# A change to a kernel

A Trainium2 kernel in raw Bass. Each change is traced through the code before it is run; then its result is given, and at the end why.

## The inputs

From the reference program:

~~~python
kernel_name = 'mk_gps_d1_gnn_r8_bff6d9'
~~~

The reference program's inputs, by name, type and shape:

~~~text
x: float32 [384, 1024]
src: int32 [12288]
dst: int32 [12288]
edge_type_5: int32 [12288]
L0_gnn_edge_type_weights: float32 [4]
L0_gnn_wq: float32 [1024, 1024]
L0_gnn_bq: float32 [1024]
L0_gnn_wk: float32 [1024, 1024]
L0_gnn_bk: float32 [1024]
L0_gnn_wv: float32 [1024, 1024]
L0_gnn_bv: float32 [1024]
L0_gnn_wiq: float32 [1024, 1024]
L0_gnn_biq: float32 [1024]
L0_gnn_wik: float32 [1024, 1024]
L0_gnn_bik: float32 [1024]
L0_gnn_wiv: float32 [1024, 1024]
L0_gnn_biv: float32 [1024]
L0_gnn_wo: float32 [1024, 1024]
L0_gnn_bo: float32 [1024]
L0_mix_Wq: float32 [1024, 1024]
L0_mix_bq: float32 [1024]
L0_mix_Wk: float32 [1024, 1024]
L0_mix_bk: float32 [1024]
L0_mix_Wv: float32 [1024, 1024]
L0_mix_bv: float32 [1024]
L0_mix_Wo: float32 [1024, 1024]
L0_mix_bo: float32 [1024]
L0_ffn_base_W: float32 [1024, 1024]
L0_ffn_base_b: float32 [1024]
L0_ffn_disc_mu: float32 [8, 1024]
L0_ffn_disc_sigma: float32 [8, 1024]
L0_ffn_down_W: float32 [8, 1024, 64]
L0_ffn_down_b: float32 [8, 64]
L0_ffn_up_W: float32 [8, 64, 1024]
L0_ffn_up_b: float32 [8, 1024]
L0_ffn_conv_W: float32 [8, 1024, 1024]
L0_ffn_conv_b: float32 [8, 1024]
~~~

## The kernel

This version passes the check below. Parts that the changes do not touch are left out, as marked.

~~~python
from contextlib import ExitStack
import concourse.bass as bass
from concourse import mybir
F32 = mybir.dt.float32
F32R = mybir.dt.float32r
I32 = mybir.dt.int32
U32 = mybir.dt.uint32
ALU = mybir.AluOpType
ACT = mybir.ActivationFunctionType
X = mybir.AxisListType.X
ds = bass.ds
P = 128
N = 384
D = 1024
NT = N // P
KB = D // P
HD = 64
HALF = 512
# ... lines 19 to 25 left out
EXPERTS = 8
R = 64
# ... lines 28 to 30 left out
SLOTS = 3
A_BASE = [4 * m for m in range(4)]
JOBS = 40
def slot_use(r):
    return r % SLOTS, (16, 16, 0)[r % SLOTS] + r // SLOTS
V2_JOBS = ((0, 1, 2, 3), (5, 6, 7, 8))
K2_FIRST = 4
# ... lines 38 to 54 stand in the diff
    with ExitStack() as ctx:
        def sb(name, shape, dt):
            return ctx.enter_context(nc.sbuf_tensor(name, shape, dt))
        def sem(name):
            return ctx.enter_context(nc.semaphore(name))
        key_dram = nc.dram_tensor("key_dram", [CH, P], F32, kind="Internal").ap()
        tables = [nc.dram_tensor(f"table{g}", [N * N, 1], F32, kind="Internal").ap() for g in range(STREAMS)]
        raw = [sb(f"raw{s}", [P, D], F32) for s in range(SLOTS)]
        w_hi = [sb(f"w_hi{s}", [P, D], F32R) for s in range(SLOTS)]
        w_lo = [sb(f"w_lo{s}", [P, D], F32R) for s in range(SLOTS)]
        xT = [sb(f"xT_{c}", [P, KB, N], F32R) for c in ("hi", "lo")]
        T0 = [sb(f"T0_{c}", [P, KB, N], F32R) for c in ("hi", "lo")]
        T1 = [sb(f"T1_{c}", [P, KB, N], F32R) for c in ("hi", "lo")]
        T2 = [sb(f"T2_{c}", [P, KB, N], F32R) for c in ("hi", "lo")]
        Q2 = sb("Q2", [P, KB, N], F32)
        V2 = sb("V2", [P, KB, N], F32)
        mask = sb("mask", [P, NT, N], F32)
        U = sb("U", [P, 6 * D], F32)
        x_rows = U[:, 0:NT * D].rearrange("p (t d) -> p t d", t=NT)
# ... lines 74 to 87 left out
        probT = [sb(f"probT_{c}", [P, NT, N], F32R) for c in ("hi", "lo")]
# ... lines 89 to 93 left out
        ones_f32 = cst[:, C_ONE:C_ONE + P]
# ... lines 95 to 109 left out
        where = sb("where", [P, CH], I32)
        stats = sb("stats", [P, NT, 2, 6], F32)
        mv = sb("mv", [P, NT, 2], F32)
        rstd = sb("rstd", [P, 4, NT], F32)
        smax = sb("smax", [P, 2, NT], F32)
# ... lines 115 to 122 stand in the diff
        conv_row = k2f[:, 0:D]
        raw_down = k2f[:, D:D + KB * R].rearrange("p (k r) -> p k r", k=KB)
        raw_up = k2f[:, D + 512:D + 512 + KB * R].rearrange("p (k r) -> p k r", k=KB)
        raw_upb = k2f[:, 2 * D:2 * D + KB]
        raw_downb = k2f[:, 2 * D + 8:2 * D + 9]
        h_low = k2f[:, 2 * D + 16:2 * D + 16 + N]
# ... lines 129 to 149 stand in the diff
        edges_in = sem("edges_in")
        x_in = [sem(f"x_in{t}") for t in range(NT)]
# ... lines 152 to 156 left out
        norm_step = sem("norm_step")
# ... lines 158 to 176 left out
        vs_ready = sem("vs_ready")
# ... lines 178 to 182 left out
        score_read = sem("score_read")
# ... lines 184 to 187 left out
        prob_turned = sem("prob_turned")
        pT_hi = sem("pT_hi")
        pT_ready = sem("pT_ready")
        pv_done = sem("pv_done")
# ... lines 192 to 194 left out
        ol_ready = sem("ol_ready")
# ... lines 196 to 199 left out
        feat_ready = sem("feat_ready")
# ... lines 201 to 204 left out
        ml_ready = sem("ml_ready")
        rows_in = sem("rows_in")
        xr_in = sem("xr_in")
        res_ready = sem("res_ready")
        c_done = sem("c_done")
        x2_ready = sem("x2_ready")
        x2n_ready = sem("x2n_ready")
        x2n_mid = sem("x2n_mid")
        x2_turned = sem("x2_turned")
        x2_hi = sem("x2_hi")
# ... lines 215 to 220 stand in the diff
        small_in = sem("small_in")
        convb_in = sem("convb_in")
# ... lines 223 to 226 left out
        aug_zero = sem("aug_zero")
# ... lines 228 to 231 left out
        hT_ready = sem("hT_ready")
        pc_hi = sem("pc_hi")
        pc_ready = sem("pc_ready")
# ... lines 235 to 239 left out
        def _(sp):
            def load_weights(slot, use, src):
                sp.wait_ge(lo_ready[slot], use + 1)
                sp.dma_start(raw[slot][:], src).then_inc(w_in[slot], 16)
            for t in range(NT):
                sp.dma_start(x_rows[:, t, :], x[t * P:(t + 1) * P, :]).then_inc(x_in[t], 16)
            for m in range(4):
                with sp.Fori(0, KB // 2) as i:
# ... lines 248 to 250 left out
                    for s in range(2):
                        sp.wait_ge(key_out, 16)
                        sp.wait_ge(xt_done, NT)
                        sp.wait_ge(where_ready, i * 2 + (8 * m + s + 1))
                        sp.dma_start(key_row[:, s, :],
                                     key_dram[ds(i * 2 * CJ + CJ * (8 * m + s), CJ), :]
                                     .rearrange("c e -> (c e)").partition_broadcast(P)
# ... lines 258 to 265 stand in the diff
            sp.dma_start(raw_up, upT[ds(expert, 1)].rearrange("a p k r -> (a p) k r")).then_inc(small_in, 16)
# ... lines 267 to 277 stand in the diff
                    sp.wait_ge(y_ready, half * NT + t + 1)
                    sp.dma_start(out[t * P:(t + 1) * P, c], x_rows[:, t, c]).then_inc(stored, 16)
            sp.wait_ge(stored, 16 * 2 * NT)
        @block.gpsimd
        def _(pool):
            def split_lo(slot, use):
# ... lines 284 to 290 stand in the diff
                pool.memset(tiny[:, n:n + 1], 0.0).then_inc(s, k)
            pool.memset(Q2[:, 0:2 * NT, :], ABSENT).then_inc(blanked, 1)
# ... lines 293 to 305 left out
            for g, into in enumerate([mask[:]] + later):
                pool.wait_ge(scattered[g], 16 * (DEEP + 1))
# ... lines 308 to 319 stand in the diff
                act.wait_ge(w_in[slot], use * 16 + 16)
                act.wait_ge(w_used[slot], use + 1)
                act.activation(w_hi[slot][:], raw[slot][:], ACT.Copy).then_inc(hi_ready[slot], 1)
            def guess_rstd(n):
                t = n % NT
                act.wait_ge(var_ready, n + 1)
# ... lines 326 to 340 stand in the diff
            act.dma_start(erow_i, edge_rows).then_inc(edges_in, 16)
            act.dma_start(ecol_i, edge_cols).then_inc(edges_in, 16)
            act.dma_start(bias[:], bias_cols).then_inc(const_in, 16)
            act.dma_start(disc_in[:], disc).then_inc(const_in, 16)
            norm_rows(0, xn_mid)
            split_hi(0, 0)
            for t in range(NT):
                act.wait_ge(xt_turned, t + 1)
                src, r = turned(t)
                act.activation(xT[0][:, :, r], src, ACT.Copy).then_inc(xt_hi, 1)
# ... lines 351 to 355 left out
            for m in range(4):
# ... lines 357 to 360 left out
                with act.Fori(0, KB // 2) as i:
                    for s in range(2):
                        split_hi(1 - s, A_BASE[m] + i + s)
                        act.wait_ge(w_used[s], A_BASE[m] + i + 2)
# ... lines 365 to 372 left out
            def v2_out(half):
                slot, use = slot_use(V2_JOBS[half][3])
# ... lines 375 to 378 left out
            def k2_hi(j, r):
                slot, use = slot_use(r)
# ... lines 381 to 396 left out
            def pair(j):
                rk, rq, rm, rv = pair_jobs(j)
                last = j == KB - 1
# ... lines 400 to 409 left out
                def square(dst, bank, n, r):
                    slot, use = slot_use(r)
                    act.wait_ge(w_used[slot], use + 2)
                    act.activation(dst, PS[:, bank, 0:N], ACT.Square,
                                   bias=bias[:, n * KB + j:n * KB + j + 1]).then_inc(sq_done, 1)
                if j:
                    act.wait_ge(pv_done, 2 * j)
                act.activation(vs[:, :, :, 0:HD],
                               v2_rows[:, :, j * P:(j + 1) * P].rearrange("p t (h d) -> p t h d", h=2),
                               ACT.Copy).then_inc(vh_ready, 1)
# ... lines 420 to 431 left out
                if j:
                    out_hi(j - 1)
                    act.wait_ge(feat_ready, j)
                square(sq_q, 1, 6, rq)
# ... lines 436 to 441 stand in the diff
                act.activation(sq_q, sq_q, ACT.Exp, scale=-0.5).then_inc(feat_exp, 1)
# ... lines 443 to 448 stand in the diff
                    act.wait_ge(ml_ready, j)
                act.activation(mix_v, PS[:, 1, 0:N], ACT.Identity,
                               bias=bias[:, 8 * KB + j:8 * KB + j + 1]).then_inc(mixv_ready, 1)
            def pv_copy(j, h):
                act.wait_ge(pv_done, j * 2 + (h + 1))
                rows_in_psum = slice(64 * (1 - h), 64 * (1 - h) + 64)
                act.activation(pv_low[64 * h:64 * h + 64, :], PS[rows_in_psum, 7, 0:N],
                               ACT.Copy).then_inc(pv_copied, 1)
            def mix_hi(j):
                act.wait_ge(mix_ready, j + 2)
                act.activation(T2[0][:, j, :], mix_v, ACT.Copy).then_inc(mh_ready, 1)
            def out_hi(j):
                act.wait_ge(o_summed, j * 2 + 3)
                act.activation(T0[0][:, j, :], attn_o, ACT.Copy).then_inc(oh_ready, 1)
            for j in range(KB):
                pair(j)
# ... lines 465 to 493 stand in the diff
            def step(ins):
# ... lines 495 to 504 stand in the diff
            def row_norm(which, t, done):
                v, y, z, m = (rstd[:, c, t:t + 1] for c in range(4))
                dve.wait_ge(rstd_guess, NT * which + t + 1)
                step(dve.reciprocal(y, y))
                step(dve.tensor_tensor(z, y, y, ALU.mult))
                step(dve.tensor_tensor(z, z, v, ALU.mult))
                step(dve.tensor_scalar(z, z, -0.5, 1.5, ALU.mult, ALU.add))
# ... lines 512 to 531 stand in the diff
            dve.wait_ge(prep, 1)
            dve.tensor_tensor(ew_t[:, 0:4], ew_t[:, 0:4], ew[:], ALU.min).then_inc(prep, 1)
            dve.tensor_scalar(ew_t[:, 4:8], ew[:], 0.0, None, ALU.max).then_inc(prep, 1)
            def split_weights(slot, use):
                dve.wait_ge(hi_ready[slot], use + 1)
                dve.tensor_tensor(w_lo[slot][:], raw[slot][:], w_hi[slot][:].bitcast(F32),
                                  ALU.subtract).then_inc(lo_ready[slot], 1)
# ... lines 539 to 542 left out
            dve.scalar_tensor_tensor(out=erow[:, 0:P], in0=erow[:, 0:P], scalar=float(N), in1=erow[:, P:2 * P],
                                     op0=ALU.mult, op1=ALU.add).then_inc(key_calc, 1)
            for t in range(NT):
                dve.wait_ge(xt_hi, t + 1)
                src, r = turned(t)
                dve.tensor_tensor(xT[1][:, :, r], src, xT[0][:, :, r].bitcast(F32),
                                  ALU.subtract).then_inc(xt_done, 1)
            split_weights(0, 0)
            dve.wait_ge(aprep, 2)
            dve.tensor_tensor(ew[:], ew_t[:, 0:4], ew_t[:, 4:8], ALU.add).then_inc(prep, 1)
# ... lines 553 to 555 left out
            dve.scalar_tensor_tensor(out=ekey[:], in0=src_c, scalar=float(N), in1=dst_c,
                                     op0=ALU.mult, op1=ALU.add).then_inc(prep, 1)
# ... lines 558 to 574 left out
            def two_jobs(m, i):
                dst = [T0, T1, T2, None][m]
                splits_before = 8 * m
                for s in range(2):
# ... lines 579 to 581 left out
                    for c in range(CJ):
                        if c:
                            dve.wait_ge(dup_ready, job * CJ + c)
                        dve.scalar_tensor_tensor(
                            out=key_junk, in0=key_row[:, s, c * P:(c + 1) * P],
                            scalar=ekey[:, ds(ch0 + c, 1)], in1=tri, op0=ALU.is_equal, op1=ALU.mult,
                            accum_out=dup[:, ds(ch0 + c, 1)]).then_inc(dup_ready, 1)
# ... lines 589 to 641 left out
            def pv_sum(j, h):
                r = slice(64 * h, 64 * h + 64)
                dve.wait_ge(pv_copied, j * 2 + (h + 1))
                dve.scalar_tensor_tensor(out=attn_o[r, :], in0=PS[r, 7, 0:N],
                                         scalar=bias[r, 5 * KB + j:5 * KB + j + 1], in1=pv_low[r, :],
                                         op0=ALU.add, op1=ALU.add).then_inc(o_summed, 1)
            def mix_lo(j):
                dve.wait_ge(mh_ready, j + 1)
                dve.tensor_tensor(T2[1][:, j, :], mix_v, T2[0][:, j, :].bitcast(F32),
                                  ALU.subtract).then_inc(ml_ready, 1)
            def out_lo(j):
                dve.wait_ge(oh_ready, j + 1)
                dve.tensor_tensor(T0[1][:, j, :], attn_o, T0[0][:, j, :].bitcast(F32),
                                  ALU.subtract).then_inc(ol_ready, 1)
            def pair(j):
                last = j == KB - 1
                ahead = [slot_use(9 + 4 * j + n) for n in range(1, 5)]
# ... lines 659 to 665 stand in the diff
                    dve.wait_ge(score_read, j * 6 + (3 * h + 4))
                    dve.tensor_scalar(nmax[:, h, :], smax[:, h, :], -SCALE, None, ALU.mult).then_inc(nmax_ready, 1)
# ... lines 668 to 674 left out
                def turned_lo(h):
                    for t in range(NT):
                        dve.wait_ge(pT_hi, j * 6 + (3 * h + t + 1))
                        dve.tensor_tensor(probT[1][:, t, :], PS[:, TURN_BANKS[h][t], 0:N],
                                          probT[0][:, t, :].bitcast(F32), ALU.subtract).then_inc(pT_ready, 1)
# ... lines 680 to 691 left out
                dve.tensor_tensor(vs[:, :, :, HD:P],
                                  v2_rows[:, :, j * P:(j + 1) * P].rearrange("p t (h d) -> p t h d", h=2),
                                  vs[:, :, :, 0:HD].bitcast(F32), ALU.subtract).then_inc(vs_ready, 1)
# ... lines 695 to 701 left out
                dve.tensor_tensor(sq_q, sq_q, sq_k, ALU.add).then_inc(sq_summed, 1)
# ... lines 703 to 705 left out
                dve.tensor_tensor(feat[1], sq_q, feat[0].bitcast(F32), ALU.subtract).then_inc(feat_ready, 1)
# ... lines 707 to 710 left out
            for j in range(KB):
                pair(j)
# ... lines 713 to 761 stand in the diff
                                         moments[:, 1, k:k + 1]).then_inc(moment_done, 1)
            ls = [0]
            def lstep(ins):
# ... lines 765 to 771 stand in the diff
            m1 = moments[:, 3:4, :].broadcast_to([P, EXPERTS, KB])
            lstep(dve.tensor_tensor(dterm[:, 3], dterm[:, 0], m2, ALU.mult))
            lstep(dve.tensor_tensor(dterm[:, 4], dterm[:, 1], m1, ALU.mult))
            lstep(dve.tensor_tensor(dterm[:, 3], dterm[:, 3], dterm[:, 4], ALU.add))
            lstep(dve.tensor_tensor(dterm[:, 3], dterm[:, 3], dterm[:, 2], ALU.add))
            lstep(dve.tensor_reduce(loss[:, 0, :], dterm[:, 3], X, ALU.add))
            dve.wait_ge(loss_sum, 1)
            lstep(dve.tensor_copy(loss[:, 1, :], PS[:, 7, 0:EXPERTS]))
            lstep(dve.tensor_reduce(loss[:, 2, 0:1], loss[:, 1, :], X, ALU.min))
            lstep(dve.tensor_scalar(loss[:, 3, :], loss[:, 1, :], loss[:, 2, 0:1], 100.0, ALU.is_gt, ALU.mult))
            lstep(dve.tensor_tensor(loss[:, 3, :], loss[:, 3, :], eidx, ALU.add))
# ... lines 783 to 791 stand in the diff
            dve.wait_ge(down_hi, 1)
            dve.tensor_tensor(wd[:, :, R:P], raw_down, wd[:, :, 0:R].bitcast(F32), ALU.subtract).then_inc(down_ready, 1)
            dve.wait_ge(aug_hi, 2)
# ... lines 795 to 824 stand in the diff
                    dve.wait_ge(y_done, half * NT + t + 1)
                    dve.tensor_tensor(x_rows[:, t, c], PS[:, E_BANKS[half][t], :], x_rows[:, t, c],
# ... lines 827 to 839 stand in the diff
                o = PS[:, bank, 0:N]
                pe.wait_ge(hi_ready[slot], use + 1)
                for k in range(KB):
                    wh = w_hi[slot][:, k * P:(k + 1) * P]
                    pe.matmul(o, wh, src[0][:, k, :], start=(k == 0), stop=False)
                    pe.matmul(o, wh, src[1][:, k, :], start=False, stop=False)
                pe.wait_ge(lo_ready[slot], use + 2)
                for k in range(KB):
                    wl = w_lo[slot][:, k * P:(k + 1) * P]
                    last = pe.matmul(o, wl, src[0][:, k, :], start=False, stop=(k == KB - 1))
                last.then_inc(w_used[slot], 1)
# ... lines 851 to 853 left out
            def row_block(slot, use, src, banks, kp, first, final=False):
                pe.wait_ge(hi_ready[slot], use + 1)
                for part in range(2):
                    for k2 in range(2):
                        for t in range(NT):
                            rows_of(banks[t], src, w_hi, part, slot, kp, k2, t,
                                    first and part == 0 and k2 == 0, False)
                pe.wait_ge(lo_ready[slot], use + 2)
                for k2 in range(2):
# ... lines 863 to 884 stand in the diff
            pe.wait_ge(xn_mid, 1)
            turn(1, xt_turned)
            pe.wait_ge(xn_ready, 2)
            turn(2, xt_turned)
            pe.wait_ge(xt_done, NT)
            for m in range(4):
                src = [xT, xT, xT, T0][m]
# ... lines 892 to 903 left out
            def scores(j):
                pe.wait_ge(ql_ready, j + 1)
                pe.wait_ge(kl_ready, j + 1)
                for t in range(NT):
# ... lines 908 to 911 left out
                    for n, (qc, kc) in enumerate(((0, 0), (1, 0), (0, 1))):
                        for h in range(2):
                            own = slice(64 * h, 64 * h + 64)
                            last = pe.matmul(PS[:, SCORE_BANKS[h][t], 0:N], q_part[qc][own, t * P:(t + 1) * P],
# ... lines 916 to 918 left out
            def turn_probs(j, h):
                pe.wait_ge(prob_ready, j * 6 + (3 * h + 3))
                for m in range(NT):
                    for t in range(NT):
                        last = pe.transpose(PS[:, TURN_BANKS[h][m], t * P:(t + 1) * P],
                                            prob[:, h, t, m * P:(m + 1) * P], ident)
                    last.then_inc(prob_turned, 1)
            def pv(j, h):
                pe.wait_ge(pT_ready, j * 6 + (3 * h + 3))
                pe.wait_ge(o_summed, j * 2 + (h + 1))
                for m in range(NT):
                    for part in range(2):
                        last = pe.matmul(PS[:, 7, 0:N], vs[:, m, h, :], probT[part][:, m, :],
# ... lines 932 to 939 left out
            for j in range(KB):
                rk, rq, rm, rv = pair_jobs(j)
# ... lines 942 to 950 left out
                pe.wait_ge(score_read, j * 6 + 7)
# ... lines 952 to 960 left out
                pe.wait_ge(vs_ready, j + 1)
                pv(j, 0)
                turn_probs(j, 1)
                if last_pair:
                    pe.wait_ge(mixv_ready, KB + 1)
                    pe.wait_ge(ml_ready, 2)
                    row_block(*C_USES[0], T2, [PS[:, b, :] for b in C_BANKS[0]], 0, True)
                else:
                    pe.wait_ge(sq_done, 2 * j + 1)
                    column_job(*slot_use(rv), xT, 1)
                pe.wait_ge(sq_done, 2 * j + 2)
                coefficients(j)
                pv(j, 1)
# ... lines 974 to 1012 stand in the diff
                for t in range(NT):
                    r = slice(t * P, (t + 1) * P)
                    o = PS[:, E_BANKS[half][t], :]
                    pe.matmul(o, hT[0][:, r], pc[0][:, c], start=False, stop=False)
                    pe.matmul(o, hT[1][:, r], pc[0][:, c], start=False, stop=False)
                    pe.matmul(o, hT[0][:, r], pc[1][:, c], start=False, stop=True).then_inc(y_done, 1)
            def x_down():
                pe.wait_ge(down_ready, 1)
                for k in range(KB):
                    for part in range(2):
# ... lines 1023 to 1039 stand in the diff
                for k2 in range(2):
                    for part in range(2):
                        pe.matmul(o, aug[part][:, 2 * kp + k2, :], w_hi[s][:, k2 * HALF:(k2 + 1) * HALF],
                                  start=(kp == 0 and k2 == 0 and part == 0), stop=False)
                pe.wait_ge(lo_ready[s], use + 2)
                for k2 in range(2):
# ... lines 1046 to 1051 stand in the diff
def halves(w):
    return w.reshape(4, 2, P, 2, HALF).transpose(3, 0, 2, 1, 4).reshape(8, P, D)
def kernel(**inputs):
# ... lines 1055 to 1058 left out
    first = [columns(a["gnn_" + n].T) for n in ("wq", "wk", "wv", "wiq")]
    v2, k2 = halves(a["gnn_wiv"].T), columns(a["gnn_wik"].T)
# ... lines 1061 to 1066 left out
    weights = np.concatenate(first + pairs + outs + [halves(a["ffn_base_W"].T)])
    conv = np.concatenate([halves(a["ffn_conv_W"][e].T) for e in range(EXPERTS)])
# ... lines 1069 to 1104 left out
~~~

## The check

Each version is built for the chip and then run in the instruction-level simulator with its race detector on. The run must end, and the outputs must be finite and agree with the reference within bounds. A version can fail by a data race, a semaphore race, a deadlock, NaN or inf, wrong values, a read of memory that it has not written, or a refusal by the build. The simulator fills memory that was never written with NaN and refuses most reads of bytes that still belong to an earlier tile. The race detector takes semaphore waits and drains, with what follows from them, as order. Queue order serves between TensorE's matmuls and transposes, except in the row-tile case below; on another engine it does not order a compute instruction's write after an earlier compute instruction's read, whatever the distance. It also counts as data races, when nothing orders them, two engines on one PSUM bank and 32-partition quadrant, reads included; two matmuls from different row tiles of one tiling mode into one bank and quadrant; and two Pool instructions in which different Q7 cores both read or both write the same 16 partitions, the cores being counted from each operand's start partition. A wait on an engine's compute instruction covers its earlier compute instructions. Most reads of SBUF or PSUM bytes last written under another tensor's name are refused, padding included.

## Change 1, to the kernel above

~~~diff
--- before.py
+++ after.py
@@ -38,17 +38,19 @@
 def pair_jobs(j):
     first = 9 + 4 * j
     return first, first + (j < KB - 1), first + 1 + (j < KB - 1), first + 2 + (j < KB - 1)
-TAIL = [slot_use(JOBS + b) for b in range(32)]
-E_AT = [16, 17, 18, 19, 20, 21, 22, 26]
-V_AT = [23, 24, 25, 27, 28, 29, 30, 31]
-DVE_SPLITS = (25, 28, 30, 31)
-C_USES, E_USES, V_USES = TAIL[:16], [TAIL[i] for i in E_AT], [TAIL[i] for i in V_AT]
+TAIL = [slot_use(JOBS + b) for b in range(23)]
+SPARE = 4
+C_USES = TAIL[:16]
+E_USES = [(SLOTS + n, 0) for n in range(SPARE)] + TAIL[16:20]
+V_USES = [(SLOTS + n, 1) for n in range(SPARE)] + TAIL[20:23] + [(SLOTS, 2)]
+POOL_V = (0, 2, 4, 6)
 SCORE_BANKS = ((2, 3, 4), (5, 6, 2))
 TURN_BANKS = ((2, 3, 4), (5, 6, 2))
 V2_BANKS = ((2, 3, 4), (5, 6, 7))
 C_BANKS = ((3, 4, 1), (0, 5, 2))
-E_BANKS = ((4, 5, 3), (0, 1, 2))
-LN_BANKS = (6, 0, 2)
+E_BANKS = ((3, 2, 6), (0, 4, 5))
+V_BANKS = (1, 7)
+LN_BANKS = ((6, 0, 2), (6, 4, 0))
 C_ID, C_TRI, C_ONES, C_EIDX, C_ONE, C_ALL = 0, 128, 256, 384, 392, 520
 def gps_layer(nc, x, out, weights, conv, down, upT, up_b, down_b, conv_b, disc, bias_cols,
               rows, edge_weights, edge_rows, edge_cols, consts):
@@ -115,8 +117,13 @@
         nmax = sb("nmax", [P, 2, NT], F32)
         ssum = sb("ssum", [P, 2, NT], F32)
         rsum = sb("rsum", [P, 2, NT], F32)
-        tiny = sb("tiny", [P, 24], F32)
+        tiny = sb("tiny", [P, 32], F32)
         PS = ctx.enter_context(nc.psum_tensor("PS", [P, 8, HALF], F32))
+        raw += [V2[:].rearrange("p k n -> p (k n)")[:, n * D:(n + 1) * D] for n in range(3)]
+        raw += [mask[:].rearrange("p t n -> p (t n)")[:, 0:D]]
+        for part, k_tile, p_tile in ((w_hi, T1[0], probT[0]), (w_lo, T1[1], probT[1])):
+            part += [k_tile[:].rearrange("p k n -> p (k n)")[:, n * D:(n + 1) * D] for n in range(3)]
+            part += [p_tile[:].rearrange("p t n -> p (t n)")[:, 0:D]]
         row_bo = Q2[:].rearrange("p k n -> p (k n)")[:, 0:3 * D].rearrange("p (r d) -> p r d", r=3)
         k2f = U[:, NT * D:2 * NT * D]
         blank = [Q2[:, g * NT:(g + 1) * NT, :] for g in range(2)]
@@ -129,21 +136,22 @@
         h_sum = k2f[:, 2 * D + 400:2 * D + 400 + N]
         xn_T = V2[:]
         sq_junk = k2f[:, 2 * D + 16:2 * D + 16 + N]
+        sq_junk_act = k2f[:, 2 * D + 400:2 * D + 400 + N]
         t0h = T0[0][:].rearrange("p k n -> p (k n)")
         t0l = T0[1][:].rearrange("p k n -> p (k n)")
         wd = t0h[:, 0:KB * P].rearrange("p (k m) -> p k m", k=KB)
         hT = [t0h[:, D:D + N], t0h[:, D + N:D + 2 * N]]
         aug = [t0l[:, c * D:(c + 1) * D].rearrange("p (k m) -> p k m", k=KB) for c in range(2)]
-        pc = [T1[c][:].rearrange("p k n -> p (k n)")[:, 0:D] for c in range(2)]
+        pc = [T2[c][:].rearrange("p k n -> p (k n)")[:, 0:D] for c in range(2)]
         disc_in = sb("disc_in", [P, 2, EXPERTS, KB], F32)
         dterm = sb("dterm", [P, 5, EXPERTS, KB], F32)
         moments = sb("moments", [P, 4, KB], F32)
         loss = sb("loss", [P, 5, EXPERTS], F32)
         pick_i = sb("pick_i", [P, 1], I32)
-        w_in = [sem(f"w_in{s}") for s in range(SLOTS)]
-        hi_ready = [sem(f"hi_ready{s}") for s in range(SLOTS)]
-        lo_ready = [sem(f"lo_ready{s}") for s in range(SLOTS)]
-        w_used = [sem(f"w_used{s}") for s in range(SLOTS)]
+        w_in = [sem(f"w_in{s}") for s in range(SLOTS + SPARE)]
+        hi_ready = [sem(f"hi_ready{s}") for s in range(SLOTS + SPARE)]
+        lo_ready = [sem(f"lo_ready{s}") for s in range(SLOTS + SPARE)]
+        w_used = [sem(f"w_used{s}") for s in range(SLOTS + SPARE)]
         cst_in = sem("cst_in")
         const_in = sem("const_in")
         ew_in = sem("ew_in")
@@ -215,6 +223,7 @@
         x2_done = sem("x2_done")
         x2_copied = sem("x2_copied")
         moment_done = sem("moment_done")
+        moment_sq = sem("moment_sq")
         loss_step = sem("loss_step")
         loss_sum = sem("loss_sum")
         idx_ready = sem("idx_ready")
@@ -258,8 +267,16 @@
                                      ).then_inc(key_in[s], 16)
             for r in range(JOBS):
                 load_weights(*slot_use(r), weights[32 + r])
-            for b, (s, use) in enumerate(C_USES + E_USES[:7]):
-                load_weights(s, use, weights[72 + b])
+            for b in range(16):
+                load_weights(*C_USES[b], weights[72 + b])
+                if b == 5:
+                    sp.wait_ge(vs_ready, KB)
+                if b == 7:
+                    sp.wait_ge(score_read, KB * 6 + 1)
+                if 5 <= b < 9:
+                    load_weights(*E_USES[(b - 5)], weights[72 + 16 + (b - 5)])
+            for e in range(4, 8):
+                load_weights(*E_USES[e], weights[72 + 16 + e])
             sp.wait_ge(idx_ready, 1)
             expert = sp.value_load(pick_i[0:1, 0:1], min_val=0, max_val=EXPERTS - 1)
             sp.dma_start(raw_down, down[ds(expert, 1)].rearrange("a p k r -> (a p) k r")).then_inc(small_in, 16)
@@ -267,11 +284,10 @@
             sp.dma_start(raw_upb, up_b[ds(expert, 1)].rearrange("a p k -> (a p) k")).then_inc(small_in, 16)
             sp.dma_start(raw_downb[0:R, :], down_b[ds(expert, 1)].rearrange("a r o -> (a r) o")).then_inc(small_in, 16)
             for b, (s, use) in enumerate(V_USES):
+                load_weights(s, use, conv[ds(expert * 8 + b, 1)].rearrange("a p n -> (a p) n"))
                 if b == 3:
                     sp.dma_start(conv_row, conv_b[ds(expert, 1)].rearrange("a d -> (a d)").partition_broadcast(P)
                                  ).then_inc(convb_in, 16)
-                    load_weights(*E_USES[7], weights[72 + 23])
-                load_weights(s, use, conv[ds(expert * 8 + b, 1)].rearrange("a p n -> (a p) n"))
             for half in range(2):
                 c = slice(half * HALF, (half + 1) * HALF)
                 for t in range(NT):
@@ -284,7 +300,8 @@
                 pool.wait_ge(hi_ready[slot], use + 1)
                 pool.tensor_tensor(w_lo[slot][:], raw[slot][:], w_hi[slot][:].bitcast(F32),
                                    ALU.subtract).then_inc(lo_ready[slot], 1)
-            given = [(lo_ready[s], 1) for s in range(SLOTS)] + [(w_used[s], 1) for s in range(SLOTS)] + [
+            given = [(lo_ready[s], 1) for s in range(SLOTS + SPARE)] + [
+                (w_used[s], 1) for s in range(SLOTS + SPARE)] + [
                 (where_ready, 2), (bank_free[0], 1), (bank_free[1], 1), (score_read, 1),
                 (mixv_ready, 1), (mix_ready, 1), (o_summed, 1)]
             for n, (s, k) in enumerate(given):
@@ -308,12 +325,18 @@
                 pool.dma_start(into, tables[g].rearrange("(t p n) o -> p t (n o)", t=NT, p=P)).then_inc(mask_in, 16)
             pool.wait_ge(ql_ready, KB)
             pool.dma_start(row_bo, rows.partition_broadcast(P)).then_inc(rows_in, 16)
-            pool.wait_ge(ol_ready, KB)
-            pool.wait_ge(ml_ready, KB)
+            pool.wait_ge(prob_turned, KB * 6)
+            pool.wait_ge(feat_ready, KB)
             pool.dma_start(x_rows, x.rearrange("(t p) d -> p t d", p=P)).then_inc(xr_in, 16)
-            for b in range(2, 32):
-                if b not in DVE_SPLITS:
-                    split_lo(*TAIL[b])
+            pool.wait_ge(w_used[C_USES[15][0]], C_USES[15][1] + 2)
+            pool.memset(t0l[:, 0:2 * D].bitcast(F32), 0.0).then_inc(aug_zero, 1)
+            pool.memset(hT[0][R:P, :].bitcast(F32), 0.0).then_inc(aug_zero, 1)
+            pool.memset(hT[1][R:P, :].bitcast(F32), 0.0).then_inc(aug_zero, 1)
+            pool.wait_ge(aug_zero, 3)
+            pool.memset(hT[0][R:R + 1, :].bitcast(F32), 1.0).then_inc(aug_zero, 1)
+            split_lo(*E_USES[7])
+            for b in POOL_V:
+                split_lo(*V_USES[b])
         @block.scalar
         def _(act):
             def split_hi(slot, use):
@@ -326,15 +349,13 @@
                 act.activation(rstd[:, 1, t:t + 1], rstd[:, 0, t:t + 1], ACT.Sqrt).then_inc(rstd_guess, 1)
             def norm_rows(which, done):
                 guess_rstd(NT * which)
-                if which:
-                    split_hi(*E_USES[1])
                 guess_rstd(NT * which + 1)
                 act.wait_ge(rstd_ready, NT * which + 2)
                 act.activation(xn_rows[:, 1, :], x_rows[:, 1, :], ACT.Identity, scale=rstd[:, 2, 1:2],
                                bias=rstd[:, 3, 1:2]).then_inc(done, 1)
                 guess_rstd(NT * which + 2)
-            def turned(t):
-                b = LN_BANKS[t]
+            def turned(t, which=0):
+                b = LN_BANKS[which][t]
                 return PS[:, b:b + 2, :].rearrange("p b (k n) -> p (b k) n", k=4), slice(t * P, (t + 1) * P)
             act.dma_start(ew[:], edge_weights.partition_broadcast(P)).then_inc(ew_in, 16)
             act.dma_start(cst[:], consts).then_inc(cst_in, 16)
@@ -436,6 +457,8 @@
                 turned_hi(0)
                 split_hi(*ahead[2])
                 square(sq_k, 0, 7, rm)
+                if last:
+                    mix_value(j, rv)
                 pv_copy(j, 0)
                 turned_hi(1)
                 act.wait_ge(sq_summed, j + 1)
@@ -443,6 +466,9 @@
                 act.wait_ge(feat_exp, j + 1)
                 act.activation(feat[0], sq_q, ACT.Copy).then_inc(feat_hi, 1)
                 split_hi(*ahead[3])
+                if not last:
+                    mix_value(j, rv)
+            def mix_value(j, rv):
                 slot, use = slot_use(rv)
                 act.wait_ge(w_used[slot], use + 2)
                 if j:
@@ -465,29 +491,56 @@
             pv_copy(KB - 1, 1)
             mix_hi(KB - 1)
             out_hi(KB - 1)
-            for b in range(2, 17):
-                split_hi(*TAIL[b])
-            norm_rows(1, x2n_mid)
-            for t in range(NT):
+            def x2_high(t):
                 act.wait_ge(x2_turned, t + 1)
-                src, r = turned(t)
-                act.activation(xT[0][:, :, r], src, ACT.Copy).then_inc(x2_hi, 1)
-            for t in range(NT):
-                act.wait_ge(x2_done, t + 1)
-                src, r = turned(t)
-                act.activation(xn_T[:, :, r], src, ACT.Copy).then_inc(x2_copied, 1)
-            for b in range(18, 30):
-                split_hi(*TAIL[b])
+                banks, r = turned(t, 1)
+                act.activation(xT[0][:, :, r], banks, ACT.Copy).then_inc(x2_hi, 1)
+            def x2_copy(t):
+                banks, r = turned(t, 1)
+                act.activation(xn_T[:, :, r], banks, ACT.Copy).then_inc(x2_copied, 1)
+            for b in range(2, 16):
+                split_hi(*C_USES[b])
+                if b == 2:
+                    act.wait_ge(pv_done, 2 * KB)
+                if 6 <= b < 10:
+                    split_hi(*E_USES[b - 6])
+                if b == 10:
+                    act.activation(tiny[:, 24:25], tiny[:, 24:25], ACT.Sqrt)
+            guess_rstd(NT)
+            guess_rstd(NT + 1)
+            x2_high(0)
+            for n in range(3):
+                act.wait_ge(lo_ready[SLOTS + n], 2)
+            x2_copy(0)
+            guess_rstd(NT + 2)
+            x2_high(1)
+            split_hi(*E_USES[4])
+            split_hi(*E_USES[5])
+            x2_copy(1)
+            split_hi(*E_USES[6])
+            x2_high(2)
+            x2_copy(2)
+            act.wait_ge(x2_copied, NT)
+            for k in range(3, KB):
+                if k > 3:
+                    act.wait_ge(moment_sq, k - 3)
+                act.activation(sq_junk_act, xn_T[:, k, :], ACT.Square,
+                               accum_out=moments[:, 1, k:k + 1]).then_inc(moment_sq, 1)
+            split_hi(*E_USES[7])
+            for b in range(5):
+                split_hi(*V_USES[b])
             act.wait_ge(hdown_done, 1)
             act.activation(h_low[0:R, :], PS[R:2 * R, 7, 0:N], ACT.Copy).then_inc(hlow_ready, 1)
+            split_hi(*V_USES[5])
             act.wait_ge(h_step, 2)
             act.activation(hT[0][0:R, :], h_sum[0:R, :], ACT.Copy).then_inc(hT_hi, 1)
-            split_hi(*TAIL[30])
-            act.wait_ge(w_used[V_USES[3][0]], V_USES[3][1] + 2)
-            act.activation(pc[0][:, 0:HALF], PS[:, 6, :], ACT.Copy).then_inc(pc_hi, 1)
-            split_hi(*TAIL[31])
-            act.wait_ge(w_used[V_USES[7][0]], V_USES[7][1] + 2)
-            act.activation(pc[0][:, HALF:D], PS[:, 7, :], ACT.Copy).then_inc(pc_hi, 1)
+            split_hi(*V_USES[6])
+            split_hi(*V_USES[7])
+            for half in range(2):
+                slot, use = V_USES[4 * half + 3]
+                act.wait_ge(w_used[slot], use + 2)
+                act.activation(pc[0][:, half * HALF:(half + 1) * HALF], PS[:, V_BANKS[half], :],
+                               ACT.Copy).then_inc(pc_hi, 1)
         @block.vector
         def _(dve):
             normed = [0]
@@ -495,10 +548,10 @@
                 normed[0] += 1
                 ins.then_inc(norm_step, 1)
                 dve.wait_ge(norm_step, normed[0])
-            def row_stats(which, t):
-                for c in range(2):
-                    dve.bn_stats(stats[:, t, c, :], x_rows[:, t, c * HALF:(c + 1) * HALF]).then_inc(norm_step, 1)
-                normed[0] += 2
+            def half_stats(t, c):
+                dve.bn_stats(stats[:, t, c, :], x_rows[:, t, c * HALF:(c + 1) * HALF]).then_inc(norm_step, 1)
+                normed[0] += 1
+            def row_stats(t):
                 dve.wait_ge(norm_step, normed[0])
                 step(dve.bn_aggr(mv[:, t, :], stats[:, t, :, :].rearrange("p c s -> p (c s)")))
                 dve.tensor_scalar(rstd[:, 0, t:t + 1], mv[:, t, 1:2], EPS, None, ALU.add).then_inc(var_ready, 1)
@@ -512,20 +565,26 @@
                 step(dve.tensor_tensor(z, z, y, ALU.mult))
                 dve.scalar_tensor_tensor(out=m, in0=mv[:, t, 0:1], scalar=-1.0, in1=z,
                                          op0=ALU.mult, op1=ALU.mult).then_inc(rstd_ready, 1)
-                if t != 1:
+                if which or t != 1:
                     dve.tensor_scalar(xn_rows[:, t, :], x_rows[:, t, :], mv[:, t, 0:1], z,
                                       ALU.subtract, ALU.mult).then_inc(done, 1)
-            def turned(t):
-                b = LN_BANKS[t]
+            def turned(t, which=0):
+                b = LN_BANKS[which][t]
                 return PS[:, b:b + 2, :].rearrange("p b (k n) -> p (b k) n", k=4), slice(t * P, (t + 1) * P)
             dve.wait_ge(x_in[0], 16)
-            row_stats(0, 0)
+            half_stats(0, 0)
+            half_stats(0, 1)
+            row_stats(0)
             dve.wait_ge(x_in[1], 16)
-            row_stats(0, 1)
+            half_stats(1, 0)
+            half_stats(1, 1)
+            row_stats(1)
             row_norm(0, 0, xn_ready)
             row_norm(0, 1, xn_ready)
             dve.wait_ge(x_in[2], 16)
-            row_stats(0, 2)
+            half_stats(2, 0)
+            half_stats(2, 1)
+            row_stats(2)
             row_norm(0, 2, xn_ready)
             dve.wait_ge(ew_in, 16)
             dve.tensor_scalar(ew_t[:, 0:4], ew[:], -1.0, None, ALU.mult).then_inc(prep, 1)
@@ -659,7 +718,7 @@
                 def softmax_in(h):
                     for t in range(NT):
                         dve.wait_ge(score_done, j * 6 + (2 * t + h + 1))
-                        dve.memset(tiny[:, 16 + 3 * h + t:17 + 3 * h + t], 0.0)
+                        dve.memset(tiny[:, 26 + 3 * h + t:27 + 3 * h + t], 0.0)
                         dve.tensor_tensor_reduce(prob[:, h, t, :], PS[:, SCORE_BANKS[h][t], 0:N], mask[:, t, :], 1.0,
                                                  3.0 * ABSENT, ALU.add, ALU.max,
                                                  smax[:, h, t:t + 1]).then_inc(score_read, 1)
@@ -713,49 +772,58 @@
             pv_sum(KB - 1, 1)
             mix_lo(KB - 1)
             out_lo(KB - 1)
-            dve.wait_ge(rows_in, 16)
-            dve.wait_ge(xr_in, 16)
-            for r in range(2):
+            def add_rows(r):
                 if r:
-                    dve.wait_ge(res_ready, NT)
+                    dve.wait_ge(res_ready, r * NT)
                 for t in range(NT):
                     dve.tensor_tensor(x_rows[:, t, :], x_rows[:, t, :], row_bo[:, r, :], ALU.add).then_inc(res_ready, 1)
-            dve.wait_ge(res_ready, 2 * NT)
             def add_sums(half, t):
                 c = slice(half * HALF, (half + 1) * HALF)
-                if t < NT - 1:
-                    dve.wait_ge(c_done, half * (NT - 1) + t + 1)
+                if half and t < NT - 1:
+                    dve.wait_ge(c_done, t + 1)
                 else:
                     slot, use = C_USES[8 * half + 7]
                     dve.wait_ge(w_used[slot], use + 2)
                 dve.tensor_tensor(x_rows[:, t, c], PS[:, C_BANKS[half][t], :], x_rows[:, t, c],
                                   ALU.add).then_inc(x2_ready, 1)
+            def x2_low(t):
+                dve.wait_ge(x2_hi, t + 1)
+                banks, r = turned(t, 1)
+                dve.tensor_tensor(xT[1][:, :, r], banks, xT[0][:, :, r].bitcast(F32),
+                                  ALU.subtract).then_inc(x2_done, 1)
+            for b in range(2, 16):
+                split_weights(*C_USES[b])
+                if b == 5:
+                    dve.wait_ge(rows_in, 16)
+                    dve.wait_ge(xr_in, 16)
+                    add_rows(0)
+                if b == 7:
+                    add_rows(1)
+                if 6 <= b < 10:
+                    split_weights(*E_USES[b - 6])
+                if b == 9:
+                    dve.wait_ge(res_ready, 2 * NT)
+                    for t in range(NT):
+                        add_sums(0, t)
+                    for t in range(NT):
+                        dve.wait_ge(x2_ready, t + 1)
+                        half_stats(t, 0)
             for t in range(NT):
-                add_sums(0, t)
-            for t in range(2):
                 add_sums(1, t)
                 dve.wait_ge(x2_ready, NT + t + 1)
-                row_stats(1, t)
-                if t == 0:
-                    row_norm(1, 0, x2n_ready)
-            add_sums(1, 2)
-            row_norm(1, 1, x2n_ready)
-            dve.wait_ge(x2_ready, 2 * NT)
-            row_stats(1, 2)
-            row_norm(1, 2, x2n_ready)
-            for t in range(NT):
-                dve.wait_ge(x2_hi, t + 1)
-                src, r = turned(t)
-                dve.tensor_tensor(xT[1][:, :, r], src, xT[0][:, :, r].bitcast(F32),
-                                  ALU.subtract).then_inc(x2_done, 1)
-            dve.memset(t0l[:, 0:2 * D].bitcast(F32), 0.0).then_inc(aug_zero, 1)
-            dve.memset(hT[0][R:P, :].bitcast(F32), 0.0)
-            dve.memset(hT[1][R:P, :].bitcast(F32), 0.0).then_inc(aug_zero, 1)
-            dve.wait_ge(aug_zero, 2)
-            dve.memset(hT[0][R:R + 1, :].bitcast(F32), 1.0).then_inc(aug_zero, 1)
+                half_stats(t, 1)
+                row_stats(t)
+                row_norm(1, t, x2n_ready)
+                if t:
+                    x2_low(t - 1)
+            split_weights(*E_USES[4])
+            split_weights(*E_USES[5])
+            add_rows(2)
+            x2_low(2)
+            split_weights(*E_USES[6])
             dve.wait_ge(x2_copied, NT)
             dve.tensor_reduce(moments[:, 0, :], xn_T, X, ALU.add).then_inc(moment_done, 1)
-            for k in range(KB):
+            for k in range(3):
                 if k:
                     dve.wait_ge(moment_done, k + 1)
                 dve.tensor_tensor_reduce(sq_junk, xn_T[:, k, :], xn_T[:, k, :], 1.0, 0.0, ALU.mult, ALU.add,
@@ -765,7 +833,8 @@
                 ls[0] += 1
                 ins.then_inc(loss_step, 1)
                 dve.wait_ge(loss_step, ls[0])
-            dve.wait_ge(moment_done, KB + 1)
+            dve.wait_ge(moment_done, 4)
+            dve.wait_ge(moment_sq, KB - 3)
             lstep(dve.tensor_scalar(moments[:, 2, :], moments[:, 1, :], 1.0 / N, None, ALU.mult))
             lstep(dve.tensor_scalar(moments[:, 3, :], moments[:, 0, :], -2.0 / N, None, ALU.mult))
             m2 = moments[:, 2:3, :].broadcast_to([P, EXPERTS, KB])
@@ -783,9 +852,8 @@
             lstep(dve.tensor_reduce(loss[:, 4, 0:1], loss[:, 3, :], X, ALU.min))
             lstep(dve.tensor_scalar(loss[:, 4, 0:1], loss[:, 4, 0:1], float(EXPERTS - 1), None, ALU.min))
             dve.tensor_copy(pick_i[:], loss[:, 4, 0:1]).then_inc(idx_ready, 1)
-            for t in range(NT):
-                dve.tensor_tensor(x_rows[:, t, :], x_rows[:, t, :], row_bo[:, 2, :], ALU.add).then_inc(res_ready, 1)
             dve.wait_ge(small_in, 64)
+            dve.wait_ge(aug_zero, 4)
             dve.tensor_copy(wd[:, :, 0:R], raw_down).then_inc(down_hi, 1)
             dve.tensor_copy(aug[0][:, :, 0:R], raw_up).then_inc(aug_hi, 1)
             dve.tensor_copy(aug[0][:, :, R:R + 1], raw_upb.unsqueeze(2)).then_inc(aug_hi, 1)
@@ -795,30 +863,27 @@
             dve.tensor_tensor(aug[1][:, :, 0:R], raw_up, aug[0][:, :, 0:R].bitcast(F32), ALU.subtract).then_inc(aug_ready, 1)
             dve.tensor_tensor(aug[1][:, :, R:R + 1], raw_upb.unsqueeze(2), aug[0][:, :, R:R + 1].bitcast(F32),
                               ALU.subtract).then_inc(aug_ready, 1)
-            def split_lo(b):
-                s, use = TAIL[b]
-                dve.wait_ge(hi_ready[s], use + 1)
-                dve.tensor_tensor(w_lo[s][:], raw[s][:], w_hi[s][:].bitcast(F32),
-                                  ALU.subtract).then_inc(lo_ready[s], 1)
-            split_lo(25)
+            def split_p(half):
+                c = slice(half * HALF, (half + 1) * HALF)
+                dve.wait_ge(pc_hi, half + 1)
+                dve.tensor_tensor(pc[1][:, c], PS[:, V_BANKS[half], :], pc[0][:, c].bitcast(F32),
+                                  ALU.subtract).then_inc(pc_ready, 1)
+            split_weights(*V_USES[1])
+            split_weights(*V_USES[3])
             dve.wait_ge(convb_in, 16)
             dve.wait_ge(res_ready, 3 * NT)
             for t in range(NT):
                 dve.tensor_tensor(x_rows[:, t, :], x_rows[:, t, :], conv_row, ALU.add).then_inc(res_ready, 1)
-            def split_p(half):
-                c = slice(half * HALF, (half + 1) * HALF)
-                dve.wait_ge(pc_hi, half + 1)
-                dve.tensor_tensor(pc[1][:, c], PS[:, 6 + half, :], pc[0][:, c].bitcast(F32), ALU.subtract).then_inc(pc_ready, 1)
-            split_lo(28)
             dve.wait_ge(hlow_ready, 1)
             dve.tensor_tensor(h_sum[0:R, :], PS[0:R, 7, 0:N], h_low[0:R, :], ALU.add).then_inc(h_step, 1)
             dve.wait_ge(h_step, 1)
             dve.tensor_scalar(h_sum[0:R, :], h_sum[0:R, :], raw_downb[0:R, :], 0.0, ALU.add, ALU.max).then_inc(h_step, 1)
+            split_weights(*V_USES[5])
             dve.wait_ge(hT_hi, 1)
             dve.tensor_tensor(hT[1][0:R, :], h_sum[0:R, :], hT[0][0:R, :].bitcast(F32), ALU.subtract).then_inc(hT_ready, 1)
-            split_lo(30)
+            split_weights(*V_USES[7])
             split_p(0)
-            split_lo(31)
+            split_p(1)
             def final_rows(half):
                 c = slice(half * HALF, (half + 1) * HALF)
                 for t in range(NT):
@@ -827,13 +892,12 @@
                                       ALU.add).then_inc(y_ready, 1)
             dve.wait_ge(res_ready, 4 * NT)
             final_rows(0)
-            split_p(1)
             final_rows(1)
         @block.tensor
         def _(pe):
-            def turn(t, turned):
+            def turn(t, turned, which=0):
                 for k in range(KB):
-                    last = pe.transpose(PS[:, LN_BANKS[t] + k // 4, (k % 4) * P:(k % 4 + 1) * P],
+                    last = pe.transpose(PS[:, LN_BANKS[which][t] + k // 4, (k % 4) * P:(k % 4 + 1) * P],
                                         xn_rows[:, t, k * P:(k + 1) * P], ident)
                 last.then_inc(turned, 1)
             def column_job(slot, use, src, bank):
@@ -863,22 +927,22 @@
                     for t in range(NT):
                         last = rows_of(banks[t], src, w_lo, 0, slot, kp, k2, t, False, final and k2 == 1)
                 last.then_inc(w_used[slot], 1)
-            def row_tile(bank, src, t, kp, slots, first, final):
+            def row_tile(bank, src, t, kp, uses, first, final):
                 lasts = []
-                for n, slot in enumerate(slots):
+                for n, (slot, use) in enumerate(uses):
+                    if t == 0:
+                        pe.wait_ge(hi_ready[slot], use + 1)
                     for k2 in range(2):
                         for part in range(2):
                             rows_of(bank, src, w_hi, part, slot, kp + n, k2, t,
                                     first and n == 0 and k2 == 0 and part == 0, False)
+                    if t == 0:
+                        pe.wait_ge(lo_ready[slot], use + 2)
                     for k2 in range(2):
                         last = rows_of(bank, src, w_lo, 0, slot, kp + n, k2, t, False,
-                                       final and n == 1 and k2 == 1)
+                                       final and n == len(uses) - 1 and k2 == 1)
                     lasts.append(last)
                 return lasts
-            def split_ready(slots_and_uses):
-                for slot, use in slots_and_uses:
-                    pe.wait_ge(hi_ready[slot], use + 1)
-                    pe.wait_ge(lo_ready[slot], use + 2)
             pe.wait_ge(cst_in, 16)
             pe.wait_ge(xn_ready, 1)
             turn(0, xt_turned)
@@ -974,39 +1038,37 @@
             for half in range(2):
                 banks = [PS[:, b, :] for b in C_BANKS[half]]
                 uses = C_USES[8 * half:8 * half + 8]
-                for b in range(half == 0, 6):
+                for b in range(half == 0, 5 if half else 8):
                     pe.wait_ge(ol_ready if b >= 4 else ml_ready, 2 * (b % 4) + 2)
-                    row_block(*uses[b], T2 if b < 4 else T0, banks, b % 4, b == 0)
-                split_ready(uses[6:8])
-                pe.wait_ge(ol_ready, KB)
-                slots = (uses[6][0], uses[7][0])
-                for t in range(NT):
-                    lasts = row_tile(banks[t], T0, t, 2, slots, False, True)
-                    if t < NT - 1:
-                        lasts[1].then_inc(c_done, 1)
-                for slot, last in zip(slots, lasts):
-                    last.then_inc(w_used[slot], 1)
-            pe.wait_ge(x2n_ready, 1)
-            turn(0, x2_turned)
-            pe.wait_ge(x2n_mid, 1)
-            turn(1, x2_turned)
+                    row_block(*uses[b], T2 if b < 4 else T0, banks, b % 4, b == 0, b == 7)
+            pe.wait_ge(ol_ready, KB)
+            for t in range(NT):
+                lasts = row_tile(banks[t], T0, t, 1, uses[5:8], False, True)
+                if t < NT - 1:
+                    lasts[2].then_inc(c_done, 1)
+                if t == 1:
+                    pe.wait_ge(x2n_ready, 1)
+                    turn(0, x2_turned, 1)
+            for (slot, use), last in zip(uses[5:8], lasts):
+                last.then_inc(w_used[slot], 1)
             pe.wait_ge(x2n_ready, 2)
-            turn(2, x2_turned)
-            split_ready(E_USES[0:2])
-            slots = (E_USES[0][0], E_USES[1][0])
+            turn(1, x2_turned, 1)
             for t in range(NT):
                 pe.wait_ge(x2_done, t + 1)
                 if t == NT - 1:
-                    pe.wait_ge(x2_copied, NT)
-                lasts = row_tile(PS[:, E_BANKS[0][t], :], xT, t, 0, slots, True, False)
-            for slot, last in zip(slots, lasts):
+                    pe.wait_ge(x2_copied, 1)
+                lasts = row_tile(PS[:, E_BANKS[0][t], :], xT, t, 0, E_USES[0:4], True, False)
+                if t == 0:
+                    pe.wait_ge(x2n_ready, 3)
+                    turn(2, x2_turned, 1)
+            for (slot, use), last in zip(E_USES[0:4], lasts):
                 last.then_inc(w_used[slot], 1)
-            for b in (2, 3):
-                row_block(*E_USES[b], xT, [PS[:, n, :] for n in E_BANKS[0]], b, False)
-            pe.wait_ge(loss_step, 7)
-            pe.matmul(PS[:, 7, 0:EXPERTS], ones_f32, loss[:, 0, :], start=True, stop=True).then_inc(loss_sum, 1)
-            for b in range(3):
+            pe.wait_ge(x2_copied, NT)
+            for b in range(4):
                 row_block(*E_USES[4 + b], xT, [PS[:, n, :] for n in E_BANKS[1]], b, b == 0)
+                if b == 0:
+                    pe.wait_ge(loss_step, 7)
+                    pe.matmul(PS[:, 7, 0:EXPERTS], ones_f32, loss[:, 0, :], start=True, stop=True).then_inc(loss_sum, 1)
             def y_sums(half):
                 c = slice(half * HALF, (half + 1) * HALF)
                 pe.wait_ge(pc_ready, half + 1)
@@ -1023,17 +1085,11 @@
                         last = pe.matmul(PS[:, 7, 0:N], wd[:, k, :], xT[part][:, k, :],
                                          start=(k == 0 and part == 0), stop=(k == KB - 1 and part == 1))
                 last.then_inc(hdown_done, 1)
+            x_down()
             pe.wait_ge(aug_ready, 2)
             for b, (s, use) in enumerate(V_USES):
                 half, kp = b // 4, b % 4
-                o = PS[:, 6 + half, :]
-                if b == 3:
-                    row_block(*E_USES[7], xT, [PS[:, n, :] for n in E_BANKS[1]], 3, False)
-                    x_down()
-                if b == 7:
-                    pe.wait_ge(hT_ready, 1)
-                    pe.wait_ge(aug_zero, 3)
-                    y_sums(0)
+                o = PS[:, V_BANKS[half], :]
                 if b == 4:
                     pe.wait_ge(h_step, 1)
                 pe.wait_ge(hi_ready[s], use + 1)
@@ -1046,6 +1102,8 @@
                     last = pe.matmul(o, aug[0][:, 2 * kp + k2, :], w_lo[s][:, k2 * HALF:(k2 + 1) * HALF],
                                      start=False, stop=(kp == 3 and k2 == 1))
                 last.then_inc(w_used[s], 1)
+            pe.wait_ge(hT_ready, 1)
+            y_sums(0)
             y_sums(1)
 def columns(w):
     return w.reshape(KB, P, KB, P).transpose(2, 1, 0, 3).reshape(KB, P, D)
~~~

### Trace

1. Hunks in order.
- Constants: `TAIL` has 23 uses; spare slots 3..6; new `E_USES`, `V_USES`, `POOL_V`, `E_BANKS`, `V_BANKS` (1, 7), second `LN_BANKS` (6, 4, 0).
- `tiny` widened to 32. Spare `raw` lies over `V2` and `mask`; spare `w_hi`/`w_lo` over `T1` and `probT`.
- `sq_junk_act` lies over `h_sum`; `pc` moves to `T2`; seven semaphores per kind; `moment_sq`.
- SP: E loads interleaved behind `vs_ready` and `score_read`; `conv_row` moved.
- Pool: more seeds; `x_rows` reload on new waits; `aug_zero` memsets; five splits.
- ACT: `mix_value`, new tail, Square with accumulator, a Sqrt on `tiny[:, 24:25]`.
- DVE: `half_stats`, memset columns 26..31, tail splits, row norms, `split_p`.
- PE: `row_tile` with waits, reordered tail, `x_down` earlier.

2. Slot numbers. `TAIL[b]` = `slot_use(40+b)`: b=0 gives (1,29), b=1 (2,13), b=2 (0,30), b=15 (1,34), b=16 (2,18), b=17 (0,35), b=18 (1,35), b=19 (2,19), b=20 (0,36), b=21 (1,36), b=22 (2,20). Uses per slot are consecutive. Spare slots run 0, 1, and slot 3 also 2. Every use has one hi split on ACT. The lo splits are: C2..15 and E0..6 on DVE, E7 and V0,2,4,6 on Pool, V1,3,5,7 on DVE. The counts agree.

3. Columns of `tiny`. `given` now has 7+7+7 = 21 entries, so `pool.memset(tiny[:, n:n + 1], 0.0)` writes columns 0..20. DVE writes `26 + 3 * h + t`, which is 26..31, inside 32 and clear of Pool's columns. Columns 21..25 have no writer in the printed lines.

4. The new ACT line at b == 10 is `act.activation(tiny[:, 24:25], tiny[:, 24:25], ACT.Sqrt)`. Who writes column 24 before this read? In the old code `tiny` had 24 columns, 0..23, so no unchanged left-out line can name index 24 as a constant. The Pool loop stops at 20, and the DVE memsets start at 26. The diff adds no other write to `tiny`. The column is therefore unwritten when ACT reads it on all 128 partitions. This holds on every schedule that reaches b == 10. The bytes hold the NaN fill, and the check lists a read of unwritten memory as a failure. The result feeds nothing, so the outputs are unaffected, but the read itself is the fault.

5. Does a deadlock come before that line? ACT's `split_hi(C[b])` needs `w_in` from SP and `w_used >= use+1` from PE.
- SP after C5 waits for `vs_ready >= 8`, reached in the last pair. After C7 it waits for `score_read >= 49`, which is seed 1 plus 48, also reached in the last pair.
- `load_weights(3,0)` waits for `lo_ready[3] >= 1`, which is seeded.
- ACT at b=6 splits E0, loaded after C5. At b=9 it splits E3, loaded after C8.
- C8's load needs the lo split of C5 on DVE, which comes before `add_rows(0)`.
- `xr_in` needs `prob_turned >= 48` and `feat_ready >= 8`, both from the pairs.
- DVE at b=9 runs `add_sums(0,t)` waiting for `w_used` of C7. PE needs only C1..C7 split for that.
- ACT's C10 needs PE done with C7 and the load after the lo split of C7.

All of these are met, so ACT reaches the Sqrt.

6. Earlier races: `mix_value` moved in the last pair. It reads bank 1 after `w_used` of `rv` and writes `mix_v` after `ml_ready >= j`. With j=7, `ml_ready >= 7` needs `mix_lo(6)`. The place of `mix_hi(j-1)` and `mix_lo(j-1)` within `pair` is left out. PE's `mixv_ready >= KB + 1` wait in the last pair stands before `coefficients(j)`, and ACT's `feat_hi` depends on DVE, not on that wait. The printed lines show no cycle here.

7. Spare raw writes.
- E0..E2 land in `V2`, whose rows ACT and DVE read. `vs_ready >= 8` is DVE's last read, and it reads `vs` hi, so it follows ACT's copy. The wait line for that is left out.
- E3 lands in `mask` after `score_read >= 49`, the last reader.
- ACT's writes into `probT[0]` follow `act.wait_ge(pv_done, 2 * KB)`. PE's earlier reads of `T1` are covered by the same wait. DVE's lo writes follow `hi_ready`.
- ACT's write over `probT[0]` against DVE's `turned_lo` read is ordered through `pT_ready` and then `pv_done`.

8. The `x_rows` reload waits on `prob_turned` and `feat_ready` instead of `ol_ready` and `ml_ready`. Which pair buffers alias `U[:, 0:3D]` is in left-out lines 74 to 87. No finding can be drawn from that.

9. After the Sqrt: `x2_copy(0)` against `x2_low(0)`. ACT's `x2_high(0)` increments `x2_hi`. ACT then waits only for `lo_ready[3..5] >= 2`, met long before, and `x2_copy(0)` reads banks 6 and 7. DVE's `x2_low(0)` reads the same banks after `x2_hi >= 1`. The old wait `act.wait_ge(x2_done, t + 1)` is gone.
- The Trainium skill, PSUM — Partial Sum Buffer, states that ScalarE and VectorE reading one bank and quadrant collide.
- DVE's order for t=1 is `row_stats(1)`, `row_norm(1,1)`, `x2_low(0)`. `row_norm(1,1)` waits for `rstd_guess >= 5`, from `guess_rstd(NT + 1)`, which stands before `x2_high(0)`. Nothing makes `x2_low(0)` wait for `x2_copy(0)`.
- `guess_rstd(NT+2)` comes after the copy and waits for `var_ready >= 6`, which orders it after `x2_low(0)` but not the copy.

So the two reads of banks 6 and 7 are unordered, which is a bank race. For t=2 the same holds on banks 0 and 1. For t=1, DVE's `x2_low(1)` follows `row_norm(1,2)`, and ACT's `x2_copy(1)` waits on nothing from it, so that pair is unordered as well.

10. Order of steps 4 and 9. On ACT the Sqrt stands at b == 10 of the split loop, before `x2_high(0)`. Both racing reads depend on `x2_high(0)`, so the unwritten read is met first.

11. Remaining places, briefly.
- `x2_copy` writes `V2` after the lo splits of slots 3..5 have read it.
- The V0..V2 loads into `V2` follow `idx_ready`, which follows the moments through `moment_done >= 4` and `moment_sq >= 5`.
- The `aug_zero` total is 4, and DVE waits for 4 before writing `wd` and `aug`.
- Each half of `pc` in `T2` is written after PE's V jobs of that half, long after the reads of C.
- SBUF grows by 32 bytes per partition. The 17 new semaphores cannot be totalled from the printed lines.

12. Weighing. Two faults stand. The read of `tiny[:, 24:25]`, which no line writes before it, is certain on every schedule and comes first in ACT's order. The ACT and DVE reads of banks 6 and 7 race later. If the unwritten read were reported only as NaN, or not stopped because its result is unused, the failure would show as NaN or as the bank race. The forecast is a failure by the read of memory never written.

Verdict before the run: it reads memory that it has not written, or goes out of bounds (chance of passing: 4 in 100).

### Result

The version read memory that it had not written, or went out of bounds.

~~~text
RuntimeError: Attempt to read data for sbuf tensor tiny (id: 46) accessed memory that's uninitialized
~~~

## Trying a fix

Step 4 found it: `tiny` in the message is column 24, which the Sqrt at `b == 10` reads unwritten; column 0 is seeded before ACT's first split. Step 9's unordered ACT and DVE reads also need a cure: `x2_copy` must wait for `x2_done`.

~~~diff
--- before.py
+++ after.py
@@ -497,4 +497,5 @@
                 act.activation(xT[0][:, :, r], banks, ACT.Copy).then_inc(x2_hi, 1)
             def x2_copy(t):
+                act.wait_ge(x2_done, t + 1)
                 banks, r = turned(t, 1)
                 act.activation(xn_T[:, :, r], banks, ACT.Copy).then_inc(x2_copied, 1)
@@ -506,5 +507,5 @@
                     split_hi(*E_USES[b - 6])
                 if b == 10:
-                    act.activation(tiny[:, 24:25], tiny[:, 24:25], ACT.Sqrt)
+                    act.activation(tiny[:, 24:25], tiny[:, 0:1], ACT.Sqrt)
             guess_rstd(NT)
             guess_rstd(NT + 1)
~~~

Pool writes column 0 before the seed of `w_used[0]` that `split_hi(0, 0)` waits for, so the Sqrt reads an ordered zero. Each `x2_copy(t)` now follows `x2_low(t)`. No cycle arises: `x2_low(t)` needs only guesses and high copies that stand before that copy on ACT. The left-out owners of `U` under the earlier `x_rows` reload, and the order around `mix_value`, remain the chief risks, so a pass is likelier than not. Chance of passing: 66 in 100.

The patched version failed with a data race.

~~~text
RaceCondition: Serialization hazard (Pool instruction with Q7 core 4 writing SBUF partitions 64-79 then Pool instruction with Q7 core 0 writing SBUF partitions 64-79): the earlier instruction is Pool instruction #134 and engine Pool is only synchronized with Pool instructions through #26 when the current instruction issues; two Q7 cores both reading, or both writing, the same 16 SBUF partitions at the same time can corrupt data and hang the Pool engine (seen on trn2 hardware). Make the Pool engine wait for the earlier instruction's completion before it issues the current one.
Earlier instruction:
I-1014 :  PL Memset wait:S[w_used1]>=36 out=[dt.float32@T0_lo_set:[[3072, 128], [1, 2048]]] mode=Const constant=0  update:S[aug_zero]++1
Current instruction:
I-1015 :  PL Memset out=[dt.float32@T0_hi_set+197632:[[3072, 64], [1, 384]]] mode=Const constant=0  update:S[aug_zero]++1
~~~

### A second try, on top of the first

The run shows the unwritten read gone and another fault that it hid. I-1014 zeroes `t0l` from partition 0, so Q7 core 4 writes partitions 64-79. I-1015 zeroes `hT[0][R:P, :]` from partition 64, so core 0 writes that same range, and no wait on I-1014 stands between them; Pool is synchronized only through #26. The change moved these memsets from DVE to Pool. The third starts at 64 like the second. The same slip stands at the other end: the one-row memset at partition 64 is core 0's, while `split_lo(*E_USES[7])` writes from partition 0, where core 4 owns 64-79, and its `hi_ready` wait does not cover that memset. Waits for `aug_zero` of 1 and of 4 are needed at these two boundaries.

~~~diff
--- before.py
+++ after.py
@@ -331,8 +331,10 @@
             pool.wait_ge(w_used[C_USES[15][0]], C_USES[15][1] + 2)
             pool.memset(t0l[:, 0:2 * D].bitcast(F32), 0.0).then_inc(aug_zero, 1)
+            pool.wait_ge(aug_zero, 1)
             pool.memset(hT[0][R:P, :].bitcast(F32), 0.0).then_inc(aug_zero, 1)
             pool.memset(hT[1][R:P, :].bitcast(F32), 0.0).then_inc(aug_zero, 1)
             pool.wait_ge(aug_zero, 3)
             pool.memset(hT[0][R:R + 1, :].bitcast(F32), 1.0).then_inc(aug_zero, 1)
+            pool.wait_ge(aug_zero, 4)
             split_lo(*E_USES[7])
             for b in POOL_V:
~~~

Each change of start partition on Pool, from 0 to 64 and back, now follows the completion of the memset before it. The counts 1, 3 and 4 are supplied by Pool's own earlier memsets, so no wait can block, and later increments are ordered after each wait. No space is added. Order in the unseen aliases of `U` and in the tail that runs after this point is still unproved, yet the printed waits there agree. Chance of passing: 77 in 100.

The patched version passed the check.

The pass bears out the three cures together; no run tested the `x2_done` wait or the wait for 4 alone, and the patched version was not run on a chip. The waits hold back the second memset until the first is done, Pool's split of E7 until the one-row memset is done, and each `x2_copy(t)` until `x2_low(t)` is done. The first forecast's "needs only guesses and high copies" is false: `x2_low(2)` also follows VectorE's splits of E4 and E5. Its words on `U` and `mix_value` rested on left-out lines.

## Why change 1 failed

For the first fault the check's own rule decides: this read of bytes never written stops the run, whether or not its result is used. Before the change no Sqrt read `tiny` at this place. No other printed line reads column 24, so on a chip this read would not change the outputs (not run).

For the second fault, the Trainium skill, GPSIMD Engine Reference, states that consecutive Pool instructions are no barrier between Q7 cores. The check counts cores from each operand's start partition, so memsets that start at 0 and at 64 meet on 64-79 with different cores. These memsets stood on VectorE before, where this rule does not apply.

The order of the bank reads came from `act.wait_ge(x2_done, t + 1)`, which the change dropped. That collision was not run, but the Trainium skill, PSUM — Partial Sum Buffer, states that such overlapping reads raise an error and return wrong data.

The trace in hindsight. Steps 3 and 4 decided it, and their counts hold. The result settles step 12's doubt: the read is refused although its result is unused.

Step 3 is inexact: "Columns 21..25 have no writer" leaves out the Sqrt's own output to column 24, which comes after its read. Step 12 is false: "Two faults stand" misses a third, which step 11 passed over when it counted `aug_zero` but not the start partitions of the memsets. The first try's run stopped on that race. Steps 6, 7 and 8 rested on left-out lines. Step 9's bank race was never reported by a run; the patched version waits for `x2_done` there.

To carry over. When a change adds an instruction that reads a scratch tile, list the columns that ordered earlier writes fill, and check that its input is among them, even if its result is unused. When compute instructions move to Pool, compare the start partitions of the operands of neighbouring Pool instructions, and wait for the earlier one's completion where different cores would both read or both write the same 16 partitions.
